# A change to a kernel

A Trainium2 kernel in raw Bass. Each change is traced through the code before it is run; then its result is given, and at the end why.

## The inputs

From the reference program:

~~~python
kernel_name = 'mk_recurrent_d2_jaxref_r8_ea5fa5'
~~~

The reference program's inputs, by name, type and shape:

~~~text
L0_attn_x: float32 [2, 512, 512]
L0_ffn_gate_w: float32 [512, 8]
L0_ffn_up_w: float32 [512, 1024]
L0_ffn_down_w: float32 [1024, 512]
L0_ffn_fc1_w: float32 [512, 256]
L0_ffn_fc2_w: float32 [256, 512]
L0_ffn_expert_w: float32 [256, 256]
L0_ffn_ln_gamma: float32 [512]
L0_ffn_ln_beta: float32 [512]
L1_attn_norm_w: float32 [512]
L1_attn_in_proj_w: float32 [18560, 512]
L1_attn_conv_w: float32 [10240, 4]
L1_attn_conv_b: float32 [10240]
L1_attn_dt_bias: float32 [128]
L1_attn_A_log: float32 [128]
L1_attn_Dp: float32 [128]
L1_attn_gnorm_w: float32 [8192]
L1_attn_out_proj_w: float32 [512, 8192]
L1_ffn_gate_q: int32 [1792, 512]
L1_ffn_gate_s: float32 [1792, 4]
L1_ffn_up_q: int32 [1792, 512]
L1_ffn_up_s: float32 [1792, 4]
L1_ffn_down_q: int32 [512, 1792]
L1_ffn_down_s: float32 [512, 14]
~~~

## The kernel

This version passes the check below. Parts that the changes do not touch are left out, as marked.

~~~python
from contextlib import ExitStack
import concourse.bass as bass
from concourse import mybir
F32 = mybir.dt.float32
U32 = mybir.dt.uint32
I32 = mybir.dt.int32
F32R = mybir.dt.float32r
ALU = mybir.AluOpType
ACT = mybir.ActivationFunctionType
P = 128
T = 1024
NT = T // P
D = 512
KD = D // P
NB = 2
SEQ = T // NB
TB = SEQ // P
# ... lines 18 to 24 left out
HEADS = 128
HP = 64
GROUPS = 8
NST = 128
HG = HEADS // GROUPS
CG = HG * HP
KC = CG // P
# ... lines 32 to 34 left out
KI = INT // P
# ... lines 36 to 38 left out
class Sems:
    def __init__(self, nc, ctx):
        self.nc, self.ctx = nc, ctx
    def __call__(self, name):
        return self.ctx.enter_context(self.nc.semaphore(name))
# ... lines 44 to 51 left out
    nc.tensor.matmul(dst, l_hi, r_hi, start=start, stop=False)
    nc.tensor.matmul(dst, l_hi, r_lo, start=False, stop=False)
    return nc.tensor.matmul(dst, l_lo, r_hi, start=False, stop=stop)
def layer0(nc, a, x1, x1_mv, ident, x1_dram, x1_stored, table):
    with ExitStack() as ctx:
        sem = Sems(nc, ctx)
        def sb(name, shape, dt=F32):
            return ctx.enter_context(nc.sbuf_tensor(name, shape, dt))
# ... lines 60 to 74 left out
        hid = xn
# ... lines 76 to 95 left out
        at = sb("at", [P, NT, 8], U32)
# ... lines 97 to 146 left out
        def _(sp):
# ... lines 148 to 172 left out
        def _(pe):
# ... lines 174 to 256 left out
        def _(act):
# ... lines 258 to 269 left out
            for n in range(NB):
# ... lines 271 to 302 left out
                for t in range(TB + 2):
                    g = n * TB + t
                    if t < TB:
# ... lines 306 to 310 left out
                        nc.scalar.activation(routed[:, t % 2, :], ps_a[:, i % 4, :], ACT.Copy,
                                             scale=rsum[:, g:g + 1]).then_inc(act_took, 1)
# ... lines 313 to 319 left out
        def _(dve):
# ... lines 321 to 345 left out
            for n in range(NB):
# ... lines 347 to 361 left out
                for t in range(TB):
# ... lines 363 to 369 left out
                    for j in range(1, TOPK):
                        add = nc.vector.scalar_tensor_tensor(mixed[:, t, :], shifted[:, g % 2, j, :], wexp[:, g, j:j + 1],
# ... lines 372 to 408 left out
        def _(pool):
# ... lines 410 to 430 left out
def layer1_inputs(nc, a, xn, mv, x1_stored, ident, ones, h_hi, h_lo, group_dram, acs_dram, g_dram):
    with ExitStack() as ctx:
        sem = Sems(nc, ctx)
        def sb(name, shape, dt=F32):
            return ctx.enter_context(nc.sbuf_tensor(name, shape, dt))
# ... lines 436 to 469 left out
        ps = ctx.enter_context(nc.psum_tensor("m_ps", [P, 8, 512], F32))
# ... lines 471 to 530 left out
        def pe_down(pe, i):
            m, first = i % KI, 4 if i < KI else 0
# ... lines 533 to 544 left out
        def pe_turn(src, first):
            for t in range(NT):
                mm = nc.tensor.transpose(ps[:, first + t // 4, (t % 4) * P:(t % 4 + 1) * P],
                                         src[:, t * P:(t + 1) * P], ident[:])
            mm.then_inc(turned, 1)
# ... lines 550 to 566 left out
        def act_out(act, j):
# ... lines 568 to 570 left out
            bank = j + 4 if j < TB else j - TB
# ... lines 572 to 579 left out
        def act_decay(act, n):
            for t in range(n * TB, (n + 1) * TB):
                act.wait_ge(acs_ready, t + 1)
                last = acs[:, (t + 1) * P - 1:(t + 1) * P]
# ... lines 584 to 668 left out
        def _(sp):
# ... lines 670 to 705 left out
        def _(pe):
# ... lines 707 to 760 left out
        def _(act):
# ... lines 762 to 810 left out
        def _(dve):
# ... lines 812 to 821 left out
            nc.vector.tensor_scalar(meansq[:], meansq[:], EPS, None, ALU.add).then_inc(meansq_ready, 1)
# ... lines 823 to 836 left out
            for m in range(KI):
# ... lines 838 to 841 left out
                for n in range(NB):
                    dve.wait_ge(silu_ready[n], m + 1)
                    nc.vector.tensor_tensor(gated[:, 0, :] if n == 0 else inner1[:, m, :], gated[:, n, :],
                                            ps[:, 2 * n + 1, :], ALU.mult).then_inc(inner_ready[n], 1)
                    if n == 0:
                        dve_in_lo(dve, m)
                if m == 0:
                    for n in range(NB):
                        dve.wait_ge(dt_proj, n + 1)
                        nc.vector.tensor_scalar(v[:, n, :], ps[:, 4 + n, :], dtb[:, 0:1], None,
                                                ALU.add).then_inc(v_ready, 1)
# ... lines 853 to 864 left out
        def _(pool):
# ... lines 866 to 887 left out
            for i in range(KI, 2 * KI):
                rest_down(i)
# ... lines 890 to 910 stand in the diff
        def sb(name, shape, dt=F32):
            return ctx.enter_context(nc.sbuf_tensor(name, shape, dt))
        mask = sb("s_mask", [P, P])
        par = sb("s_par", [P, 2, 66])
        steps = sb("s_steps", [P, 2, 3, TB, HG])
        cdecay = sb("s_cdecay", [P, 2, 2, HG])
        skip4 = sb("s_skip4", [P, 2, KC])
        w_raw = sb("s_w_raw", [P, 2, 2 * KD * P])
        w_hi = sb("s_w_hi", [P, 2, 2 * KD * P], F32R)
        w_lo = sb("s_w_lo", [P, 2, 2 * KD * P], F32R)
        wo_raw = sb("s_wo_raw", [P, 2, D])
# ... lines 922 to 928 stand in the diff
        hid = sb("s_hid", [P, KC, SEQ])
        gate = sb("s_gate", [P, KC, SEQ])
        b_l = sb("s_b_l", [P, 2, TB - 1, NST])
        cbt = sb("s_cbt", [P, 2, TB, P])
        hdt = sb("s_hdt", [P, 2, TB, P])
        hdd = sb("s_hdd", [P, 2, TB - 1, P])
        state = sb("s_state", [P, 2, TB - 1, P])
# ... lines 936 to 943 stand in the diff
        ssq = sb("s_ssq", [P, SEQ])
        meansq = sb("s_meansq", [P, TB])
        rms = sb("s_rms", [P, TB])
        rrms = sb("s_rrms", [P, TB])
        ps = ctx.enter_context(nc.psum_tensor("s_ps", [P, BANKS, 512], F32))
        ps_o = ctx.enter_context(nc.psum_tensor("s_ps_o", [P, TB, 512], F32))
        mask_loaded = sem("s_mask_loaded")
        par_loaded = [sem(f"s_par_loaded{b}") for b in range(2)]
        w_loaded = [sem(f"s_w_loaded{b}") for b in range(2)]
# ... lines 953 to 959 stand in the diff
        op_took = sem("s_op_took")
        w_hi_ready = sem("s_w_hi_ready")
# ... lines 962 to 964 left out
        skip_ready = sem("s_skip_ready")
        tap_ready = sem("s_tap_ready")
        conv_chain = sem("s_conv_chain")
        th_ready = sem("s_th_ready")
        tile_ready = sem("s_tile_ready")
        tg_ready = sem("s_tg_ready")
        state_chain = sem("s_state_chain")
        diff_ready = sem("s_diff_ready")
# ... lines 973 to 979 stand in the diff
        sq_ready = sem("s_sq_ready")
        ssq_ready = sem("s_ssq_ready")
        rms_ready = sem("s_rms_ready")
        rrms_ready = sem("s_rrms_ready")
        back = [sem(f"s_back{n}") for n in range(NB)]
# ... lines 985 to 987 left out
        class Unit:
# ... lines 989 to 991 left out
            def ahead(self, n):
                if n == 1:
                    return Unit(self.g + self.b, 1 - self.b, first=not self.scans)
                return self if n == 0 else Unit(self.g - 1 + self.b, 1 - self.b)
            def at(self, per, i):
                return self.u * per + i + 1
# ... lines 998 to 1019 stand in the diff
            return [c for c in range(NLOAD) if LOADS[c] == ("HG", k) or k == BC_SLOT and LOADS[c][0] == "BC"]
        def loads_at_start(k):
            return loads_of(k) if k == 0 else [LOADS.index(("HG", k))] if k == BC_SLOT else []
        def loads_ahead(k):
            return [c for c in loads_of(k + 1) if c not in loads_at_start(k + 1)] if k + 1 < KC else []
        def conv_tile(v, i):
            j = CONVS[i]
            return bT[:, v.b, :] if j == 0 else cT[:, v.b, :] if j == 1 else hid[:, j - 2, :]
        def channel_tile_before(un, k):
# ... lines 1029 to 1039 stand in the diff
            else:
                sp.wait_ge(out_ready, TB)
# ... lines 1042 to 1056 stand in the diff
                sp.wait_ge(out_ready, t + 1)
                sp.dma_start(out[:, t, :], acc[:, t, :]).then_inc(out_stored, 16)
        def sp_params(sp, v, wait):
            if wait is not None:
                sp.wait_ge(y_hi_ready, wait)
                sp.wait_ge(y_lo_ready, wait)
# ... lines 1063 to 1065 left out
            sp.dma_start(steps[:, v.b].rearrange("p s t h -> p s (t h)"),
                         src[:, :, v.b * TB * HG:(v.b + 1) * TB * HG]).then_inc(par_loaded[v.b], 16)
# ... lines 1068 to 1071 left out
        def sp_load(sp, v, c, free=True):
            slot, _ = load_slot(v, c)
# ... lines 1074 to 1077 left out
        def sp_rows(sp, v, k, free=True):
            for h in (2 * k, 2 * k + 1):
                if free:
                    sp.wait_ge(diff_ready, v.u * HG + h - 3)
                    sp.wait_ge(scale_ready, v.u * HG + h - 3)
                sp.dma_start(rows[:, h % 4, :], acs_dram[bass.ds(v.g * HG + h, 1), v.b * SEQ:(v.b + 1) * SEQ]
                             .to_broadcast((P, SEQ))).then_inc(rows_loaded[h % 4], 16)
        def sp_unit(sp, un):
# ... lines 1086 to 1088 left out
            for k in range(KC):
# ... lines 1090 to 1094 left out
                job = ("T", *divmod(k + 2, KC))
# ... lines 1096 to 1109 left out
        def pe_project(pe, v, c, half, dst, kind):
            slot, _ = load_slot(v, c)
            pe.wait_ge(w_hi_ready, v.at(NLOAD, c))
            pe.wait_ge(w_lo_ready, v.at(NLOAD, c))
            cols = slice(v.b * SEQ, (v.b + 1) * SEQ)
            for k in range(KD):
                at = slice((half * KD + k) * P, (half * KD + k + 1) * P)
                mm = three_passes(nc, dst, w_hi[:, slot, at], w_lo[:, slot, at], h_hi[:, k, cols], h_lo[:, k, cols],
# ... lines 1118 to 1124 stand in the diff
            mm.then_inc(done["CB"], 1)
        def pe_bt(pe, v, dst):
            for i in range(TB - 1):
                c = slice(i * P, (i + 1) * P)
                mm = nc.tensor.transpose(dst[:, c], bT[:, v.b, c], ident[:])
            mm.then_inc(done["BT"], 1)
        def pe_turn(pe, v, k, dst):
            pe.wait_ge(tile_ready, v.at(NCONV, CONVS.index(2 + k)))
            for i in range(TB):
                c = slice(i * P, (i + 1) * P)
                mm = nc.tensor.transpose(dst[:, c], hid[:, k, c], ident[:])
            mm.then_inc(done["T"], 1)
        def pe_state(pe, v, k, dst):
            pe.wait_ge(took["BT"], v.at(1, 0))
            pe.wait_ge(took["T"], v.at(KC, k))
            for i in range(TB - 1):
                mm = nc.tensor.matmul(dst[:, i * P:(i + 1) * P], b_l[:, v.b, i, :], hdd[:, k % 2, i, :],
                                      start=True, stop=True)
            mm.then_inc(done["ST"], 1)
        def pe_op(pe, v, k, tiles):
            if tiles[0] == 0:
                for s in (wo_hi_ready, wo_lo_ready, y_hi_ready, y_lo_ready):
                    pe.wait_ge(s, v.at(KC, k))
            for t in tiles:
                c = slice(t * P, (t + 1) * P)
                mm = three_passes(nc, ps_o[:, t, :], y_hi[:, k % 2, c], y_lo[:, k % 2, c], wo_hi[:, k % 2, :],
                                  wo_lo[:, k % 2, :], k == 0, k == KC - 1)
            if tiles[-1] == TB - 1:
                mm.then_inc(op_done, 1)
        def pe_ssq(pe, v, dst):
            pe.wait_ge(ssq_ready, v.at(KC - 1, KC - 2))
# ... lines 1156 to 1213 stand in the diff
            if not (first and c < 2):
                act_done(act, v, c - 2)
            nc.scalar.activation(w_hi[:, slot, :], w_raw[:, slot, :], ACT.Copy).then_inc(w_hi_ready, 1)
# ... lines 1217 to 1223 stand in the diff
            for h in (2 * k, 2 * k + 1):
                act.wait_ge(rows_loaded[h % 4], 16 * (v.u * (HG // 4) + h // 4 + 1))
                for i in range(TB):
                    c = slice(i * P, (i + 1) * P)
                    ins = nc.scalar.activation(lm[:, h % 4, c], rows[:, h % 4, c], ACT.Relu,
                                               bias=steps[:, v.b, 2, i, h:h + 1], scale=-1.0)
                ins.then_inc(diff_ready, 1)
        def act_exps(act, v, k):
            for h in (2 * k, 2 * k + 1):
                act.wait_ge(diff_ready, v.at(HG, h))
                nc.scalar.activation(lm[:, h % 4, :], lm[:, h % 4, :], ACT.Exp, scale=-1.0).then_inc(exp_ready, 1)
        def act_scale(act, v, k, first=False):
            if not first:
                act.wait_ge(took["OFF"], v.u * KC + k - 1)
            for h in (2 * k, 2 * k + 1):
                e = h % 2
                nc.scalar.activation(scale[e * HP:(e + 1) * HP, k % 2, :], rows[e * HP:(e + 1) * HP, h % 4, P:],
                                     ACT.Exp).then_inc(scale_ready, 1)
        def act_tap(act, v, i, src):
            j = CONVS[i]
            act.wait_ge(done["H"], v.at(NCONV, i))
            act.wait_ge(par_loaded[v.b], 48 * (v.g + 1))
            if not v.first or i >= 2:
                act.wait_ge(tile_ready, v.u * NCONV + i - 1)
# ... lines 1248 to 1256 stand in the diff
                act.wait_ge(took["G"], v.u * KC + k)
            nc.scalar.activation(tg[:], src, ACT.Tanh, scale=0.5).then_inc(tg_ready, 1)
        def act_y(act, un, k):
# ... lines 1260 to 1273 stand in the diff
                act.wait_ge(op_done, un.u * KC + k - 1)
            nc.scalar.activation(wo_hi[:, k % 2, :], wo_raw[:, k % 2, :], ACT.Copy).then_inc(wo_hi_ready, 1)
        def act_rms(act, v):
            act.wait_ge(ssq_took, v.at(1, 0))
# ... lines 1278 to 1284 stand in the diff
                two_on = (un.ahead(job[1]), job[2]) if exists(un, job) else None
                b_and_c = k == BC_SLOT and not un.last
                if tile:
                    act_tap(act, *tile)
# ... lines 1289 to 1328 stand in the diff
                if k >= 2 or not v.first:
                    dve.wait_ge(done["OFF"], v.u * KC + k - 1)
                nc.vector.tensor_copy(state[:, k % 2, 0, :], src[:, 0:P]).then_inc(state_chain, 1)
# ... lines 1332 to 1338 left out
            ins.then_inc(state_chain if c == 1 else took["ST"], 1)
        def dve_turn(dve, v, k, src):
            dve.wait_ge(done["T"], v.at(KC, k))
            pair = slice(2 * k, 2 * k + 2)
            by_head = src.rearrange("p (c h e) -> p c h e", c=TB, h=2)
            nc.vector.tensor_tensor(hdd[:, k % 2].rearrange("p c (h e) -> p c h e", h=2), by_head[:, 0:TB - 1],
                                    steps[:, v.b, 1, 0:TB - 1, pair].unsqueeze(3).to_broadcast((P, TB - 1, 2, HP)),
                                    ALU.mult)
# ... lines 1347 to 1356 stand in the diff
                dve.wait_ge(tap_ready, v.at(NCONV, i))
            else:
                dve.wait_ge(conv_chain, (v.u * NCONV + i) * 2 + d - 1)
# ... lines 1360 to 1373 stand in the diff
            nc.vector.tensor_tensor(cbt[:, v.b], src.rearrange("p (c i) -> p c i", c=TB),
                                    mask[:].unsqueeze(1).to_broadcast((P, TB, P)), ALU.mult).then_inc(took["CB"], 1)
        def dve_bt(dve, v, src):
            dve.wait_ge(done["BT"], v.at(1, 0))
            nc.vector.tensor_copy(b_l[:, v.b].rearrange("p c n -> p (c n)"), src[:, 0:3 * P]).then_inc(took["BT"], 1)
        def dve_skip(dve, v):
# ... lines 1380 to 1387 stand in the diff
            dve.wait_ge(ssq_done, v.at(1, 0))
            nc.vector.tensor_scalar(meansq[:], src[:, 3 * P:3 * P + TB], 1.0 / CG, 256 * EPS, ALU.mult,
                                    ALU.add).then_inc(ssq_took, 1)
        def dve_out(dve, v):
            dve.wait_ge(rms_ready, v.at(1, 0))
            nc.vector.reciprocal(rrms[:], rms[:]).then_inc(rrms_ready, 1)
            dve.wait_ge(rrms_ready, v.at(1, 0))
            dve.wait_ge(op_done, v.at(KC, KC - 1))
# ... lines 1396 to 1466 stand in the diff
            for t in range(TB, NT):
                dve_total(dve, t)
        def pool_w(pool, v, c):
            slot, _ = load_slot(v, c)
            pool.wait_ge(w_hi_ready, v.at(NLOAD, c))
            nc.gpsimd.tensor_tensor(w_lo[:, slot, :], w_raw[:, slot, :], w_hi[:, slot, :].bitcast(F32),
                                    ALU.subtract).then_inc(w_lo_ready, 1)
        def pool_sum(pool, un, k):
            pool.wait_ge(sq_ready, un.at(KC, k))
            if k > 1:
                pool.wait_ge(ssq_ready, un.u * (KC - 1) + k - 1)
            elif not un.first:
# ... lines 1479 to 1514 stand in the diff
            with eng.Fori(0, GROUPS - 1) as g:
                unit(eng, Unit(g, 1))
                unit(eng, Unit(g + 1, 0))
            unit(eng, Unit(GROUPS - 1, 1, last=True))
            if end:
                end(eng)
        with nc.Block() as block:
            @block.sync
            def _(sp):
                schedule(sp, sp_unit, sp_last)
            @block.tensor
            def _(pe):
                schedule(pe, pe_unit, pe_last)
            @block.scalar
            def _(act):
                schedule(act, act_unit, lambda e: act_rms(e, Unit(GROUPS - 1, 1)))
            @block.vector
            def _(dve):
                schedule(dve, dve_unit, dve_last)
            @block.gpsimd
            def _(pool):
                schedule(pool, pool_unit, None)
def program(nc, a, out):
    with ExitStack() as ctx:
        def sb(name, shape, dt=F32):
            return ctx.enter_context(nc.sbuf_tensor(name, shape, dt))
# ... lines 1541 to 1546 left out
        g_dram = dram("g_dram", [P, NT, D])
# ... lines 1548 to 1577 left out
def kernel(**inputs):
# ... lines 1579 to 1606 left out
    par = []
# ... lines 1608 to 1626 left out
~~~

## The check

Each version is built for the chip and then run in the instruction-level simulator with its race detector on. The run must end, and the outputs must be finite and agree with the reference within bounds. A version can fail by a data race, a semaphore race, a deadlock, NaN or inf, wrong values, a read of memory that it has not written, or a refusal by the build. The simulator fills memory that was never written with NaN and refuses most reads of bytes that still belong to an earlier tile.

## Change 1, to the kernel above

~~~diff
--- before.py
+++ after.py
@@ -890,21 +890,26 @@
 BC_SLOT = 2
 LOADS = [("HG", k) for k in range(BC_SLOT)] + [("BC", 0)] + [("HG", k) for k in range(BC_SLOT, KC)]
 NLOAD = len(LOADS)
-CONVS = [2 + k for k in range(BC_SLOT)] + [0, 1] + [2 + k for k in range(BC_SLOT, KC)]
+CONVS = [2 + k for k in range(BC_SLOT)] + [1, 0] + [2 + k for k in range(BC_SLOT, KC)]
 NCONV = len(CONVS)
+C_AT, B_AT = CONVS.index(1), CONVS.index(0)
 def slot_jobs(k):
     def ahead(i):
         return i // KC, i % KC
-    jobs = [("ST", *ahead(k + 1)), ("DIAG", 0, k), ("OFF", 0, k), ("T", *ahead(k + 2))]
+    before, after = ("Y", "X") if k < BC_SLOT else ("X", "Y")
+    jobs = [("C", ("OFF", 0, k)), ("B", ("DIAG", 0, k)), ("C", ("ST", *ahead(k + 1)))]
+    if k == 5:
+        jobs += [(before, ("CB", 1, 0))]
+    if k == 6:
+        jobs += [(before, ("BT", 1, 0))]
+    jobs += [("C", ("T", *ahead(k + 2)))]
     if k == BC_SLOT:
-        jobs += [("H", 1, CONVS.index(0)), ("H", 1, CONVS.index(1))]
-    if k == 5:
-        jobs += [("CB", 1, 0), ("BT", 1, 0)]
-    return jobs + [("G", 1, k), ("H", 1, CONVS.index(2 + k))]
-JOBS = [job for k in range(KC) for job in slot_jobs(k)]
+        jobs += [("Y", ("H", 1, C_AT)), ("X", ("H", 1, B_AT))]
+    return jobs + [("C" if k == BC_SLOT else before, ("G", 1, k)), (after, ("H", 1, CONVS.index(2 + k)))]
+JOBS = [job for k in range(KC) for _, job in slot_jobs(k)]
+ROLE = {job: role for k in range(KC) for role, job in slot_jobs(k)}
 PER = {"ST": KC, "DIAG": KC, "OFF": KC, "H": NCONV, "T": KC, "G": KC, "CB": 1, "BT": 1}
 BANKS = 4
-assert len(JOBS) % BANKS == 0
 def mixer(nc, a, acc, ident, ones, h_hi, h_lo, group_dram, acs_dram, x1_dram, g_dram, out):
     with ExitStack() as ctx:
         sem = Sems(nc, ctx)
@@ -922,7 +927,6 @@
         wo_hi = sb("s_wo_hi", [P, 2, D], F32R)
         wo_lo = sb("s_wo_lo", [P, 2, D], F32R)
         cv = sb("s_cv", [P, 2, SEQ])
-        th = sb("s_th", [P, 2, SEQ])
         tg = sb("s_tg", [P, SEQ])
         bT = sb("s_bT", [P, 2, SEQ])
         cT = sb("s_cT", [P, 2, SEQ])
@@ -936,8 +940,7 @@
         rows = sb("s_rows", [P, 4, SEQ])
         lm = sb("s_lm", [P, 4, SEQ])
         scale = sb("s_scale", [P, 2, 3 * P])
-        ysum = sb("s_ysum", [P, 2, SEQ])
-        yoff = sb("s_yoff", [P, 2, 3 * P])
+        yoff = sb("s_yoff", [P, 3 * P])
         y_hi = sb("s_y_hi", [P, 2, SEQ], F32R)
         y_lo = sb("s_y_lo", [P, 2, SEQ], F32R)
         sq = sb("s_sq", [P, 2, SEQ])
@@ -953,7 +956,7 @@
         wo_loaded = [sem(f"s_wo_loaded{b}") for b in range(2)]
         rows_loaded = [sem(f"s_rows_loaded{i}") for i in range(4)]
         done = {kind: sem(f"s_{kind.lower()}_done") for kind in PER}
-        took = {kind: sem(f"s_{kind.lower()}_took") for kind in PER}
+        took = {kind: sem(f"s_{kind.lower()}_took") for kind in PER if kind != "DIAG"}
         ssq_done = sem("s_ssq_done")
         ssq_took = sem("s_ssq_took")
         op_done = sem("s_op_done")
@@ -973,7 +976,7 @@
         exp_ready = sem("s_exp_ready")
         scale_ready = sem("s_scale_ready")
         m_ready = sem("s_m_ready")
-        pool_chain = sem("s_pool_chain")
+        y_chain = sem("s_y_chain")
         y_ready = sem("s_y_ready")
         y_hi_ready = sem("s_y_hi_ready")
         y_lo_ready = sem("s_y_lo_ready")
@@ -998,22 +1001,25 @@
         def exists(un, job):
             return not un.last if job[1] else un.scans
         def bank_free(pe, un, job):
-            pos, owner = JOBS.index(job) - BANKS, un
+            pos, owner = JOBS.index(job) - 1, un
             while True:
                 if pos < 0:
                     if not owner.scans:
                         return
-                    pos, owner = pos + len(JOBS), before(un)
-                if exists(owner, JOBS[pos]):
+                    pos, owner = pos + len(JOBS), before(owner)
+                if bank_of(owner, JOBS[pos]) == bank_of(un, job) and exists(owner, JOBS[pos]):
                     kind, ahead, i = JOBS[pos]
                     u = (un.u if owner is un else un.u - 1) + ahead
-                    pe.wait_ge(took[kind], u * PER[kind] + i + 1)
+                    pe.wait_ge(freed[kind], u * PER[kind] + i + 1)
                     return
-                pos -= BANKS
+                pos -= 1
         def before(un):
             return Unit(-1, 1) if un.first else un.ahead(-1)
-        def bank(job):
-            return ps[:, JOBS.index(job) % BANKS, :]
+        freed = {**took, "DIAG": y_lo_ready, "H": tile_ready}
+        def bank_of(un, job):
+            return {"B": 0, "C": 1, "X": 2 + un.b, "Y": 3 - un.b}[ROLE[job]]
+        def bank(un, job):
+            return ps[:, bank_of(un, job), :]
         def load_slot(v, c):
             return (v.b + c) % 2, NLOAD * v.g + (NLOAD * v.b + c) // 2 + 1
         def loads_of(k):
@@ -1029,11 +1035,12 @@
             if not (un.scans if k == 0 else not un.last):
                 return None
             i = CONVS.index(2 + (k - 1) % KC)
-            return un.ahead(1 if k else 0), i, bank(("H", 1, i))
+            return un.ahead(1 if k else 0), i, bank(un if k else before(un), ("H", 1, i))
         UNITS = NB * GROUPS
         x1_b = w_raw[:].rearrange("p b (h d) -> p (b h) d", d=D)
+        g_b = w_lo[:].rearrange("p b (h d) -> p (b h) d", d=D).bitcast(F32)
         def ffn_b(t):
-            return (cv if t % TB < 2 else th)[:, t % 2, :]
+            return g_b[:, t % TB, :]
         def sp_back(sp, n):
             if n == 0:
                 sp.wait_ge(w_lo_ready, UNITS * NLOAD)
@@ -1042,15 +1049,14 @@
             sp.dma_start(x1_b, x1_dram[:, n * TB:(n + 1) * TB, :]).then_inc(back[n], 16)
             if n == 0:
                 sp.wait_ge(tile_ready, UNITS * NCONV)
-            sp.dma_start(cv[:], g_dram[:, n * TB:n * TB + 2, :]).then_inc(back[n], 16)
-            sp.dma_start(th[:], g_dram[:, n * TB + 2:(n + 1) * TB, :]).then_inc(back[n], 16)
+            sp.dma_start(g_b, g_dram[:, n * TB:(n + 1) * TB, :]).then_inc(back[n], 16)
         def product(eng, tensor_tensor, t):
             eng.wait_ge(op_took, (UNITS - NB + t // TB) * TB + t % TB + 1)
-            eng.wait_ge(back[t // TB], 48)
+            eng.wait_ge(back[t // TB], 32)
             tensor_tensor(acc[:, t, :], acc[:, t, :], ffn_b(t), ALU.mult).then_inc(product_ready, 1)
         def dve_total(dve, t):
             dve.wait_ge(product_ready, t + 1)
-            dve.wait_ge(back[t // TB], 48)
+            dve.wait_ge(back[t // TB], 32)
             nc.vector.tensor_tensor(acc[:, t, :], acc[:, t, :], x1_b[:, t % TB, :], ALU.add).then_inc(out_ready, 1)
         def sp_out(sp, tiles):
             for t in tiles:
@@ -1118,7 +1124,7 @@
                                   k == 0, k == KD - 1)
             mm.then_inc(done[kind], 1)
         def pe_cb(pe, v, dst):
-            pe.wait_ge(tile_ready, v.at(NCONV, CONVS.index(1)))
+            pe.wait_ge(tile_ready, v.at(NCONV, B_AT))
             for i in range(TB):
                 c = slice(i * P, (i + 1) * P)
                 mm = nc.tensor.matmul(dst[:, c], bT[:, v.b, c], cT[:, v.b, c], start=True, stop=True)
@@ -1156,58 +1162,63 @@
             for t in range(TB):
                 mm = nc.tensor.matmul(dst[:, 3 * P + t:3 * P + t + 1], ssq[:, t * P:(t + 1) * P], ones[:, 0:1], start=True, stop=True)
             mm.then_inc(ssq_done, 1)
+        def pe_diag(pe, v, k, dst):
+            pe.wait_ge(m_ready, v.at(HG, 2 * k + 1))
+            pe.wait_ge(took["T"], v.at(KC, k))
+            for j in range(TB):
+                c = slice(j * P, (j + 1) * P)
+                for e in range(2):
+                    mm = nc.tensor.matmul(dst[e * HP:(e + 1) * HP, c], hdt[:, k % 2, j, e * HP:(e + 1) * HP],
+                                          lm[:, (2 * k + e) % 4, c], start=True, stop=True)
+            mm.then_inc(done["DIAG"], 1)
+        def pe_off(pe, v, k, dst):
+            pe.wait_ge(took["ST"], v.at(KC, k))
+            for j in range(TB - 1):
+                mm = nc.tensor.matmul(dst[:, j * P:(j + 1) * P], state[:, k % 2, j, :],
+                                      cT[:, v.b, (j + 1) * P:(j + 2) * P], start=True, stop=True)
+            mm.then_inc(done["OFF"], 1)
         def pe_unit(pe, un):
             prev = before(un)
             for k in range(KC):
                 done_pair = (un, k - 1) if k else (prev, KC - 1)
-                for job in slot_jobs(k):
+                for _, job in slot_jobs(k):
                     kind, n, i = job
-                    if exists(un, job):
-                        v = un.ahead(n)
-                        dst = bank(job)
-                        bank_free(pe, un, job)
-                        if kind == "CB":
-                            pe_cb(pe, v, dst)
-                        elif kind == "BT":
-                            pe_bt(pe, v, dst)
-                        elif kind == "ST":
-                            pe_state(pe, v, i, dst)
-                        elif kind == "T":
-                            pe_turn(pe, v, i, dst)
-                        elif kind == "H":
-                            j = CONVS[i]
-                            c, half = (LOADS.index(("BC", 0)), j) if j < 2 else (LOADS.index(("HG", j - 2)), 0)
-                            pe_project(pe, v, c, half, dst, "H")
-                        elif kind == "G":
-                            pe_project(pe, v, LOADS.index(("HG", i)), 1, dst, "G")
-                        elif kind == "DIAG":
-                            pe.wait_ge(m_ready, v.at(HG, 2 * k + 1))
-                            pe.wait_ge(took["T"], v.at(KC, k))
-                            for e in range(2):
-                                for j in range(TB):
-                                    c = slice(j * P, (j + 1) * P)
-                                    mm = nc.tensor.matmul(dst[e * HP:(e + 1) * HP, c],
-                                                          hdt[:, k % 2, j, e * HP:(e + 1) * HP],
-                                                          lm[:, (2 * k + e) % 4, c], start=True, stop=True)
-                            mm.then_inc(done["DIAG"], 1)
-                        else:
-                            if k == 0 and not un.first:
-                                pe_ssq(pe, prev, dst)
-                            pe.wait_ge(took["ST"], v.at(KC, k))
-                            for j in range(TB - 1):
-                                mm = nc.tensor.matmul(dst[:, j * P:(j + 1) * P], state[:, k % 2, j, :],
-                                                      cT[:, un.b, (j + 1) * P:(j + 2) * P], start=True, stop=True)
-                            mm.then_inc(done["OFF"], 1)
-                    if done_pair[0].scans and kind in ("DIAG", "OFF"):
-                        if kind == "DIAG" and done_pair[1] == 0 and not un.first:
+                    if kind == "T" and done_pair[0].scans:
+                        if done_pair[1] == 0 and not un.first:
                             pe.wait_ge(op_took, un.u * TB)
-                        pe_op(pe, *done_pair, (0, 1) if kind == "DIAG" else (2, 3))
+                        pe_op(pe, *done_pair, (0, 1))
+                        pe_op(pe, *done_pair, (2, 3))
+                    if not exists(un, job):
+                        continue
+                    v = un.ahead(n)
+                    dst = bank(un, job)
+                    bank_free(pe, un, job)
+                    if kind == "CB":
+                        pe_cb(pe, v, dst)
+                    elif kind == "BT":
+                        pe_bt(pe, v, dst)
+                    elif kind == "ST":
+                        if k == 0 and un.scans and not un.first:
+                            pe_ssq(pe, prev, dst)
+                        pe_state(pe, v, i, dst)
+                    elif kind == "T":
+                        pe_turn(pe, v, i, dst)
+                    elif kind == "H":
+                        j = CONVS[i]
+                        c, half = (LOADS.index(("BC", 0)), j) if j < 2 else (LOADS.index(("HG", j - 2)), 0)
+                        pe_project(pe, v, c, half, dst, "H")
+                    elif kind == "G":
+                        pe_project(pe, v, LOADS.index(("HG", i)), 1, dst, "G")
+                    elif kind == "DIAG":
+                        pe_diag(pe, v, k, dst)
+                    else:
+                        pe_off(pe, v, k, dst)
         def pe_last(pe):
             v = Unit(GROUPS - 1, 1)
             pe_op(pe, v, KC - 1, (0, 1))
             pe_op(pe, v, KC - 1, (2, 3))
             pe.wait_ge(took["OFF"], v.at(KC, KC - 1))
-            pe_ssq(pe, v, ps[:, 0, :])
+            pe_ssq(pe, v, bank(v, ("OFF", 0, KC - 1)))
         def act_w(act, v, c, first=False):
             slot, n = load_slot(v, c)
             act.wait_ge(w_loaded[slot], 16 * n)
@@ -1217,7 +1228,7 @@
         def act_done(eng, v, c):
             u = v.u if c >= 0 else v.u - 1
             kind, k = LOADS[c % NLOAD]
-            eng.wait_ge(done["H"], u * NCONV + CONVS.index(1 if kind == "BC" else 2 + k) + 1)
+            eng.wait_ge(done["H"], u * NCONV + (B_AT if kind == "BC" else CONVS.index(2 + k)) + 1)
         def act_diff(act, v, k, first=False):
             if not first:
                 act.wait_ge(done["DIAG"], v.u * KC + k - 1)
@@ -1248,9 +1259,9 @@
             nc.scalar.activation(cv[:, i % 2, :], src, ACT.Identity,
                                  bias=par[:, v.b, 40 + j:41 + j],
                                  scale=par[:, v.b, 4 * j + 3:4 * j + 4]).then_inc(tap_ready, 1)
-        def act_tanh(act, v, i):
+        def act_tanh(act, v, i, th):
             act.wait_ge(took["H"], v.at(NCONV, i))
-            nc.scalar.activation(th[:, i % 2, :], cv[:, i % 2, :], ACT.Tanh, scale=0.5).then_inc(th_ready, 1)
+            nc.scalar.activation(th, cv[:, i % 2, :], ACT.Tanh, scale=0.5).then_inc(th_ready, 1)
         def act_gate(act, v, k, src):
             act.wait_ge(done["G"], v.at(KC, k))
             if not v.first or k:
@@ -1260,14 +1271,14 @@
             act.wait_ge(y_ready, un.at(KC, k))
             if not (un.first and k < 2):
                 act.wait_ge(op_done, un.u * KC + k - 1)
-            nc.scalar.activation(y_hi[:, k % 2, :], ysum[:, k % 2, :], ACT.Copy,
+            nc.scalar.activation(y_hi[:, k % 2, :], bank(un, ("DIAG", 0, k)), ACT.Copy,
                                  scale=par[:, un.b, 58 + k:59 + k]).then_inc(y_hi_ready, 1)
         def act_sq(act, un, k):
             if k >= 2:
                 act.wait_ge(ssq_ready, un.u * (KC - 1) + max(k - 2, 1))
             elif not un.first:
                 act.wait_ge(ssq_ready, un.u * (KC - 1))
-            nc.scalar.activation(sq[:, k % 2, :], ysum[:, k % 2, :], ACT.Square).then_inc(sq_ready, 1)
+            nc.scalar.activation(sq[:, k % 2, :], bank(un, ("DIAG", 0, k)), ACT.Square).then_inc(sq_ready, 1)
         def act_wo(act, un, k):
             act.wait_ge(wo_loaded[k % 2], 16 * (un.u * (KC // 2) + k // 2 + 1))
             if not (un.first and k < 2):
@@ -1278,7 +1289,6 @@
             nc.scalar.activation(rms[:], meansq[:], ACT.Sqrt).then_inc(rms_ready, 1)
         def act_unit(act, un):
             v = un.ahead(1)
-            b_at, c_at = CONVS.index(0), CONVS.index(1)
             for k in range(KC):
                 tile = channel_tile_before(un, k)
                 job = ("T", *divmod(k + 2, KC))
@@ -1289,40 +1299,34 @@
                 if not un.last:
                     for c in loads_at_start(k):
                         act_w(act, v, c, not un.scans)
-                if not un.scans and not b_and_c:
-                    for c in loads_ahead(k):
-                        act_w(act, v, c, not un.scans)
+                    if not b_and_c:
+                        for c in loads_ahead(k):
+                            act_w(act, v, c, not un.scans)
+                if un.scans:
+                    act_wo(act, un, k)
                 if two_on:
                     act_diff(act, *two_on, not un.scans)
+                    act_scale(act, *two_on, not un.scans)
                 if tile:
-                    act_tanh(act, *tile[:2])
+                    act_tanh(act, *tile)
                 if k == 0 and un.scans and not un.first:
                     act_rms(act, un.ahead(-1))
                 if two_on:
                     act_exps(act, *two_on)
-                    act_scale(act, *two_on, not un.scans)
+                if un.scans:
+                    act_y(act, un, k)
+                    act_sq(act, un, k)
                 if b_and_c:
-                    act_tap(act, v, b_at, bank(("H", 1, b_at)))
-                if un.scans:
-                    act_wo(act, un, k)
-                if k == 0 and not un.last:
-                    act_gate(act, v, k, bank(("G", 1, k)))
-                if un.scans and not un.last and not b_and_c:
+                    c_bank, b_bank = bank(un, ("H", 1, C_AT)), bank(un, ("H", 1, B_AT))
+                    act_tap(act, v, C_AT, c_bank)
+                    act_tap(act, v, B_AT, b_bank)
+                    act_tanh(act, v, C_AT, c_bank)
+                if not un.last:
+                    act_gate(act, v, k, bank(un, ("G", 1, k)))
+                if b_and_c:
+                    act_tanh(act, v, B_AT, b_bank)
                     for c in loads_ahead(k):
                         act_w(act, v, c, not un.scans)
-                if un.scans:
-                    act_y(act, un, k)
-                if b_and_c:
-                    act_tap(act, v, c_at, bank(("H", 1, c_at)))
-                    act_tanh(act, v, b_at)
-                if k and not un.last:
-                    act_gate(act, v, k, bank(("G", 1, k)))
-                if b_and_c:
-                    for c in loads_ahead(k):
-                        act_w(act, v, c, not un.scans)
-                    act_tanh(act, v, c_at)
-                if un.scans:
-                    act_sq(act, un, k)
         def dve_state(dve, v, k, src, c):
             if c == 0:
                 dve.wait_ge(done["ST"], v.at(KC, k))
@@ -1347,10 +1351,6 @@
             nc.vector.tensor_tensor(hdt[:, k % 2].rearrange("p c (h e) -> p c h e", h=2), by_head,
                                     steps[:, v.b, 0, :, pair].unsqueeze(3).to_broadcast((P, TB, 2, HP)),
                                     ALU.mult).then_inc(took["T"], 1)
-        def dve_m(dve, v, h):
-            dve.wait_ge(exp_ready, v.at(HG, h))
-            nc.vector.tensor_tensor(lm[:, h % 4, :], lm[:, h % 4, :], cbt[:, v.b].rearrange("p c i -> p (c i)"),
-                                    ALU.mult).then_inc(m_ready, 1)
         def dve_conv(dve, v, i, src, d):
             j = CONVS[i]
             if d == 1:
@@ -1360,14 +1360,12 @@
             dst = cv[:, i % 2, d:]
             nc.vector.scalar_tensor_tensor(dst, src[:, 0:SEQ - d], par[:, v.b, 4 * j + 3 - d:4 * j + 4 - d],
                                            dst, ALU.mult, ALU.add).then_inc(conv_chain if d < 3 else took["H"], 1)
-        def dve_silu(dve, v, i):
+        def dve_silu(dve, v, i, th):
             dve.wait_ge(th_ready, v.at(NCONV, i))
-            nc.vector.scalar_tensor_tensor(conv_tile(v, i), th[:, i % 2, :], 1.0, cv[:, i % 2, :], ALU.add,
+            nc.vector.scalar_tensor_tensor(conv_tile(v, i), th, 1.0, cv[:, i % 2, :], ALU.add,
                                            ALU.mult).then_inc(tile_ready, 1)
         def dve_gate(dve, v, k, src):
             dve.wait_ge(tg_ready, v.at(KC, k))
-            if not v.first:
-                dve.wait_ge(y_ready, (v.u - 1) * KC + k + 1)
             nc.vector.scalar_tensor_tensor(gate[:, k, :], tg[:], 1.0, src, ALU.add, ALU.mult).then_inc(took["G"], 1)
         def dve_cb(dve, v, src):
             dve.wait_ge(done["CB"], v.at(1, 0))
@@ -1380,8 +1378,8 @@
             dve.wait_ge(par_loaded[v.b], 48 * (v.g + 1))
             nc.vector.tensor_scalar(skip4[:, v.b], par[:, v.b, 50:58], 4.0, None, ALU.mult).then_inc(skip_ready, 1)
         def dve_y_lo(dve, un, k):
-            dve.wait_ge(y_hi_ready, un.at(KC, k))
-            nc.vector.scalar_tensor_tensor(y_lo[:, k % 2, :], ysum[:, k % 2, :], par[:, un.b, 58 + k:59 + k],
+            dve.wait_ge(sq_ready, un.at(KC, k))
+            nc.vector.scalar_tensor_tensor(y_lo[:, k % 2, :], bank(un, ("DIAG", 0, k)), par[:, un.b, 58 + k:59 + k],
                                            y_hi[:, k % 2, :].bitcast(F32), ALU.mult,
                                            ALU.subtract).then_inc(y_lo_ready, 1)
         def dve_ssq(dve, v, src):
@@ -1396,71 +1394,85 @@
             for t in range(TB):
                 nc.vector.scalar_tensor_tensor(acc[:, v.b * TB + t, :], ps_o[:, t, :], rrms[:, t:t + 1],
                                                acc[:, v.b * TB + t, :], ALU.mult, ALU.add).then_inc(op_took, 1)
-        def dve_y(dve, un, k):
-            dve.wait_ge(done["DIAG"], un.at(KC, k))
-            if not (un.first and k < 2):
-                dve.wait_ge(sq_ready, un.u * KC + k - 1)
-                dve.wait_ge(y_lo_ready, un.u * KC + k - 1)
-            dve.wait_ge(skip_ready, un.at(1, 0))
-            nc.vector.scalar_tensor_tensor(ysum[:, k % 2, :], hid[:, k, :], skip4[:, un.b, k:k + 1],
-                                           bank(("DIAG", 0, k)), ALU.mult, ALU.add).then_inc(took["DIAG"], 1)
+        def dve_yoff(dve, un, k):
             dve.wait_ge(done["OFF"], un.at(KC, k))
             dve.wait_ge(scale_ready, un.at(HG, 2 * k + 1))
-            if k == 0 and not un.first:
-                dve_ssq(dve, un.ahead(-1), bank(("OFF", 0, 0)))
-            nc.vector.tensor_tensor(yoff[:, k % 2, :], bank(("OFF", 0, k))[:, 0:3 * P], scale[:, k % 2, :],
+            nc.vector.tensor_tensor(yoff[:], bank(un, ("OFF", 0, k))[:, 0:3 * P], scale[:, k % 2, :],
                                     ALU.mult).then_inc(took["OFF"], 1)
+        def dve_y_skip(dve, un, k):
+            y = bank(un, ("DIAG", 0, k))
+            dve.wait_ge(done["DIAG"], un.at(KC, k))
+            dve.wait_ge(skip_ready, un.at(1, 0))
+            nc.vector.scalar_tensor_tensor(y, hid[:, k, :], skip4[:, un.b, k:k + 1], y, ALU.mult,
+                                           ALU.add).then_inc(y_chain, 1)
+        def dve_y_carried(dve, un, k):
+            y = bank(un, ("DIAG", 0, k))[:, P:]
+            dve.wait_ge(y_chain, (un.u * KC + k) * 2 + 1)
+            dve.wait_ge(took["OFF"], un.at(KC, k))
+            nc.vector.tensor_tensor(y, y, yoff[:], ALU.add).then_inc(y_chain, 1)
+        def dve_y_gated(dve, un, k):
+            y = bank(un, ("DIAG", 0, k))
+            dve.wait_ge(y_chain, (un.u * KC + k) * 2 + 2)
+            nc.vector.tensor_tensor(y, y, gate[:, k, :], ALU.mult).then_inc(y_ready, 1)
         def dve_unit(dve, un):
             v = un.ahead(1)
-            b_at, c_at = CONVS.index(0), CONVS.index(1)
             if not un.scans:
                 dve.wait_ge(mask_loaded, 16)
             for k in range(KC):
                 st_job, turn_job = ("ST", *divmod(k + 1, KC)), ("T", *divmod(k + 2, KC))
                 tile = channel_tile_before(un, k)
-                for c in range(TB - 1):
-                    if exists(un, st_job):
-                        after = un.ahead(st_job[1]), st_job[2]
-                        if c < 2:
-                            dve_m(dve, after[0], 2 * after[1] + c)
-                        dve_state(dve, *after, bank(st_job), c)
-                    if tile:
-                        dve_conv(dve, *tile, c + 1)
+                st = (un.ahead(st_job[1]), st_job[2], bank(un, st_job)) if exists(un, st_job) else None
                 if un.scans:
-                    dve_y(dve, un, k)
+                    dve_yoff(dve, un, k)
                 if tile:
-                    dve_silu(dve, *tile[:2])
+                    dve_conv(dve, *tile, 1)
+                    dve_conv(dve, *tile, 2)
+                if st:
+                    dve_state(dve, *st, 0)
+                    if k == 0 and un.scans and not un.first:
+                        dve_ssq(dve, un.ahead(-1), st[2])
+                if un.scans:
+                    dve_y_skip(dve, un, k)
+                if st:
+                    dve_state(dve, *st, 1)
+                if tile:
+                    dve_conv(dve, *tile, 3)
+                if st:
+                    dve_state(dve, *st, 2)
+                if k == 5 and not un.last:
+                    dve_cb(dve, v, bank(un, ("CB", 1, 0)))
+                if k == 6 and not un.last:
+                    dve_bt(dve, v, bank(un, ("BT", 1, 0)))
+                if un.scans:
+                    dve_y_carried(dve, un, k)
+                    dve_y_gated(dve, un, k)
+                if tile:
+                    dve_silu(dve, *tile)
+                if exists(un, turn_job):
+                    dve_turn(dve, un.ahead(turn_job[1]), turn_job[2], bank(un, turn_job))
+                if k == 3 and not un.last:
+                    dve_skip(dve, v)
                 if k == 0 and un.scans and not un.first:
                     dve_out(dve, un.ahead(-1))
-                if exists(un, turn_job):
-                    dve_turn(dve, un.ahead(turn_job[1]), turn_job[2], bank(turn_job))
-                if not un.last:
-                    if k == 5:
-                        dve_cb(dve, v, bank(("CB", 1, 0)))
-                        dve_bt(dve, v, bank(("BT", 1, 0)))
-                    if k == 3:
-                        dve_skip(dve, v)
+                if un.scans:
+                    dve_y_lo(dve, un, k)
                 if k == BC_SLOT and not un.last:
+                    c_bank, b_bank = bank(un, ("H", 1, C_AT)), bank(un, ("H", 1, B_AT))
                     for d in (1, 2, 3):
-                        dve_conv(dve, v, b_at, bank(("H", 1, b_at)), d)
-                    if un.scans:
-                        dve_y_lo(dve, un, k)
-                    dve_conv(dve, v, c_at, bank(("H", 1, c_at)), 1)
-                    dve_silu(dve, v, b_at)
-                    dve_conv(dve, v, c_at, bank(("H", 1, c_at)), 2)
-                    dve_gate(dve, v, k, bank(("G", 1, k)))
-                    dve_conv(dve, v, c_at, bank(("H", 1, c_at)), 3)
-                    dve_silu(dve, v, c_at)
-                else:
-                    if not un.last:
-                        dve_gate(dve, v, k, bank(("G", 1, k)))
-                    if un.scans:
-                        dve_y_lo(dve, un, k)
-                    if un.last and 3 <= k < 3 + TB:
-                        dve_total(dve, k - 3)
+                        dve_conv(dve, v, C_AT, c_bank, d)
+                    dve_conv(dve, v, B_AT, b_bank, 1)
+                    dve_silu(dve, v, C_AT, c_bank)
+                    dve_conv(dve, v, B_AT, b_bank, 2)
+                    dve_gate(dve, v, k, bank(un, ("G", 1, k)))
+                    dve_conv(dve, v, B_AT, b_bank, 3)
+                    dve_silu(dve, v, B_AT, b_bank)
+                elif not un.last:
+                    dve_gate(dve, v, k, bank(un, ("G", 1, k)))
+                if un.last and 3 <= k < 3 + TB:
+                    dve_total(dve, k - 3)
         def dve_last(dve):
             v = Unit(GROUPS - 1, 1)
-            dve_ssq(dve, v, ps[:, 0, :])
+            dve_ssq(dve, v, bank(v, ("OFF", 0, KC - 1)))
             dve_out(dve, v)
             for t in range(TB, NT):
                 product(dve, nc.vector.tensor_tensor, t)
@@ -1479,36 +1491,38 @@
                 pool.wait_ge(ssq_done, un.u)
             nc.gpsimd.tensor_tensor(ssq[:], sq[:, 0, :] if k == 1 else ssq[:], sq[:, k % 2, :],
                                     ALU.add).then_inc(ssq_ready, 1)
-        def pool_y(pool, un, k):
-            pool.wait_ge(took["OFF"], un.at(KC, k))
-            nc.gpsimd.tensor_tensor(ysum[:, k % 2, P:], ysum[:, k % 2, P:], yoff[:, k % 2, :],
-                                    ALU.add).then_inc(pool_chain, 1)
-            pool.wait_ge(pool_chain, un.at(KC, k))
-            nc.gpsimd.tensor_tensor(ysum[:, k % 2, :], ysum[:, k % 2, :], gate[:, k, :],
-                                    ALU.mult).then_inc(y_ready, 1)
+        def pool_m(pool, v, k):
+            pool.wait_ge(took["CB"], v.at(1, 0))
+            for h in (2 * k, 2 * k + 1):
+                pool.wait_ge(exp_ready, v.at(HG, h))
+                nc.gpsimd.tensor_tensor(lm[:, h % 4, :], lm[:, h % 4, :], cbt[:, v.b].rearrange("p c i -> p (c i)"),
+                                        ALU.mult).then_inc(m_ready, 1)
+        def pool_wo(pool, un, k):
             pool.wait_ge(wo_hi_ready, un.at(KC, k))
             nc.gpsimd.tensor_tensor(wo_lo[:, k % 2, :], wo_raw[:, k % 2, :], wo_hi[:, k % 2, :].bitcast(F32),
                                     ALU.subtract).then_inc(wo_lo_ready, 1)
         def pool_unit(pool, un):
             v = un.ahead(1)
             for k in range(KC):
-                if un.scans:
-                    if k > 1:
-                        pool_sum(pool, un, k - 1)
-                    elif k == 0 and not un.first:
-                        pool_sum(pool, un.ahead(-1), KC - 1)
+                job = ("ST", *divmod(k + 1, KC))
+                b_and_c = k == BC_SLOT and not un.last
+                if exists(un, job):
+                    pool_m(pool, un.ahead(job[1]), job[2])
                 if not un.last:
                     for c in loads_at_start(k):
                         pool_w(pool, v, c)
+                    if not b_and_c:
+                        for c in loads_ahead(k):
+                            pool_w(pool, v, c)
                 if un.scans:
-                    pool_y(pool, un, k)
-                if not un.last:
+                    pool_wo(pool, un, k)
+                    if k:
+                        pool_sum(pool, un, k)
+                if b_and_c:
                     for c in loads_ahead(k):
                         pool_w(pool, v, c)
-                elif 2 <= k < 2 + TB:
+                if un.last and 2 <= k < 2 + TB:
                     product(pool, nc.gpsimd.tensor_tensor, k - 2)
-            if un.last:
-                pool_sum(pool, un, KC - 1)
         def schedule(eng, unit, end):
             unit(eng, Unit(-1, 1))
             unit(eng, Unit(0, 0, first=True))
~~~

### Trace

1. Hunks in order.
   - `CONVS` swaps C and B (`C_AT`=2, `B_AT`=3). `slot_jobs` is reordered and carries roles.
   - `th` and `ysum` go, and `yoff` becomes single. `took["DIAG"]` goes; `y_chain` replaces `pool_chain`.
   - `bank_free`, `freed` and `bank_of` replace rotating banks with roles: B=0, C=1, X=2+b, Y=3-b.
   - `ffn_b` moves to `w_lo`, and `back` waits become 32.
   - PE order changes, with ssq placed beside ST.
   - Tanh, y and y_lo work in PSUM. The y sums move to DVE and m moves to Pool.
   - The ACT, DVE and Pool unit schedules are rewritten.

2. Do role banks keep live data apart? Take b=0, so X=2 and Y=3.
   - The previous unit has b=1 and put its slot 7 H in Y=3-1=2. `channel_tile_before` at k=0 uses `bank(before(un), ...)`, also 2.
   - Slot 0 puts G in Y=3, then H in X=2. Slot 1 does the same.
   - Slot 2 puts C in 3, B in 2, G in bank 1 and H4 in 3. Slots 3 to 7 put G in 2 and H in 3.
   - Every reader asks `bank` with the same unit and job, so names agree.

3. Does `bank_free` find the last user?
   - H0 in unit u walks back to the prior unit's slot 7 H. It waits `tile_ready` at `(u-1+1)*10+9+1`, raised by slot 0's silu.
   - G0 in bank 3 finds the prior G7 in X=2+1=3 and waits `took["G"]`.
   - OFF 0 finds ("T",1,1) in bank 1 and waits `took["T"]` at u*8+2.
   - In unit -1, DIAG and OFF do not exist. DIAG 0 of unit 0 falls through and returns at `if not owner.scans`.
   - OFF 3 waits for G2, and G2 waits for `took["T"]` of channel 4. The search goes back one unit at most, so `un.u - 1` is right.

4. Bank 0: PE DIAG, then DVE `dve_y_skip` after `done["DIAG"]`.
   - `dve_y_carried` waits `(u*8+k)*2+1` and gated waits +2. With two increments per slot these are exact.
   - `act_y` waits `y_ready`; `act_sq` follows on ACT. `dve_y_lo` waits `sq_ready`, so two engines never read the bank together.
   - The next DIAG waits `y_lo_ready`.
   - The Trainium skill ("PSUM — Partial Sum Buffer") forbids two PSUM tensor inputs to one Vector instruction and demands 4-byte writes. Each new Vector instruction has one PSUM input and one SBUF input, in fp32.

5. Tanh into the H bank.
   - `act_tanh` waits `took["H"]`, raised by d=3, the last reader of `src`. `dve_silu` waits `th_ready`, and its other tensor input is `cv` in SBUF.
   - `tile_ready` then frees the bank. ACT and DVE alternate on it, with no overlap.

6. Slot 2 by hand.
   - PE: H2 into Y; H3 into X after tile 1's `tile_ready`; G2 into bank 1; H4 into Y after C's silu.
   - ACT: tap C, tap B (needs tile 1 complete), tanh C, gate, tanh B, load c=4.
   - DVE: conv C 1-3, conv B 1, silu C, conv B 2, gate, conv B 3, silu B. Silu C needs tanh C, which needs tap B, which needs H3 and tile 1; all come earlier.
   - Gate needs G2, which needs `took["T"]` from the earlier turn and c=3 from the start of the slot. Tanh B comes after gate on ACT, and conv B 3 after gate on DVE. No cycle.
   - `conv_chain`: C makes 5 and 6, B makes 7 and 8; B's d=2 waits 3*2+1=7.
   - `tile_ready` rises in the order 1, 2, 3, then 4 in slot 3. `act_done` for BC uses `B_AT`, the later half. `pe_cb` waits `B_AT`, covering both tiles.

7. Ordinary slot k, is there a cycle?
   - ACT `act_diff` for k+2 waits DIAG k. That needs m of k (Pool slot k-1, from exps in slot k-2) and `y_lo` of k-1.
   - `act_scale` waits `took["OFF"]` of k, and `dve_yoff` is DVE's first work. Its scale came in slot k-2.
   - DVE state needs ST k+1, which needs OFF k taken and turn k+1 from slot k-1.
   - PE's op for k-1 needs `y_hi`, `y_lo` and `wo_lo` from slot k-1.
   - `act_y` needs op k-2, done in slot k-1. Pool's sum needs this slot's sq, which needs no later Pool work. The chain advances.

8. Slots 5 and 6.
   - CB goes to X after G4, BT to X after G5. DVE takes CB before y_carried; PE issues CB before the op of k-1, with no dependence on this slot's y.
   - `pool_m` for the next unit's channel 0 comes in slot 7 and waits `took["CB"]`. Reuse of `cbt` follows the old DIAGs, which waited for m.

9. Slot 0 with ssq.
   - `pe_ssq` writes columns 384..387 of bank 1 after OFF is taken, then ST writes 0..383. A later start clears bits, not data, per the PSUM page.
   - `dve_ssq` comes before state c=2 raises `took["ST"]`, so T cannot overwrite it.
   - `act_rms` follows tanh, and `dve_out` waits for rms and op 7, issued in slot 0 before T. Slot 1's first op waits `op_took` at u*4.
   - Sum 7 now runs in slot 7. At k=1 Pool waits `ssq_done` at u before rewriting ssq. At the tail, `pe_last` waits the final OFF before using bank 1, and DVE names the same bank.

10. Removed waits.
    - `dve_gate` lost its `y_ready` wait. The reader is now `dve_y_gated`, earlier on DVE, and `dve_y_lo` between them waits `sq_ready`, which implies `y_ready`.
    - `y_hi` reuse waits op k-2, and `y_lo` inherits that through `sq_ready`. `sq[k%2]` waits sum k-2.
    - Single `yoff`: the previous reader is y_carried, whose `y_chain` increment gated waited for.
    - Does y_gated see gate 7 in the last unit, where no G follows? Many DVE instructions and self-waits lie between. A self-wait on a DVE instruction issued after gate 7 covers that write.
    - DIAG's loop swap changes no result: each product is start and stop, in its own columns and partitions.

11. The tail.
    - `g_b` views `w_lo` as [128,4,512]. The DMA follows `tile_ready` at 160, so every H is finished and, in PE order, every G.
    - The second half waits `out_ready` 4, after the totals that waited for the products. Two DMAs of 16 give 32.
    - Is SP blocked at 160 while ACT needs `wo` for slot 0? The call place and the wo load are in left-out lines; the printed lines show no cycle.

12. Weighing. SBUF shrinks and PSUM stays at 4+4 banks. The riskiest access is the in-place work on bank 0 with ACT and DVE readers. It is closed by `dve.wait_ge(sq_ready, ...)` and `freed` mapping DIAG to `y_lo_ready`. The remaining doubt is the unseen SP order. No fault was found, so a pass is the forecast.

Verdict before the run: it passes the check (chance of passing: 84 in 100).

### Result

The version passed the check. It also gave the right result on a Trainium2 chip.

## Why change 1 passed

A near version failed with a data race:

~~~text
PsumBankConflict: PSUM bank conflict (core 0): DVE READ(s_ps) and the earlier PE WRITE(s_ps) both use PSUM bank 1, partitions 0-31, and nothing orders them: the earlier instruction is PE instruction #2408 and engine DVE is only synchronized with PE instructions through #2405.
Prior Instruction I-5845 :  PE Matmult out=[dt.float32@s_ps_set+768:[[2048, 128], [1, 128]]] in=[dt.float32@s_hdd_set+640:[[768, 128], [1, 128]], dt.float32@s_b_l_set+640:[[768, 128], [1, 128]]] start_tensor_calc=True stop_tensor_calc=True tile_size=(128, 128) tile_position=(0, 0)  update:S[s_st_done]++1
[cut]
~~~

From that version to this one:

~~~diff
--- before.py
+++ after.py
@@ -1429,7 +1429,7 @@
                     dve_conv(dve, *tile, 2)
                 if st:
+                    dve_state(dve, *st, 0)
                     if k == 0 and un.scans and not un.first:
                         dve_ssq(dve, un.ahead(-1), st[2])
-                    dve_state(dve, *st, 0)
                 if un.scans:
                     dve_y_skip(dve, un, k)
~~~

The easiest place to break was bank 1 in slot 0. PE issues `pe_ssq(pe, prev, dst)` and then `pe_state` into the same "C" bank. The sums use columns 384 to 387 and the state products use 0 to 383, but disjoint columns do not help: by the PSUM skill page, two engines on one bank and quadrant conflict at any address.

`dve_ssq` waits only for `ssq_done`, which PE raises before its three state matmuls. What keeps the read safe is that `dve_state(dve, *st, 0)` stands first on DVE. Its `dve.wait_ge(done["ST"], v.at(KC, k))` covers the last of those matmuls. The next PE writer of the bank, T, waits for `took["ST"]`, raised by state copy c=2, after the sums are read.

The near version put `dve_ssq` ahead of that call. Its message has a DVE read of bank 1 against PE #2408, which updates `s_st_done`, with DVE synchronized only through #2405. The three-instruction gap equals `TB - 1` state matmuls, so #2405 is likely the last ssq matmul. The message does not name the DVE instruction; `dve_ssq` is the likely one.

The trace in hindsight. The forecast was right, but its reasons closed this risk only in part. Step 9 came closest: it placed `dve_ssq` before the copy that lets T in, and noted that clearing bits keeps the data. It did not ask whether DVE reads while PE still writes the state products, and did not quote the `done["ST"]` wait. Step 12 then ranked bank 0 as riskiest. Step 11 rested on left-out lines for SP's order; the pass settles that doubt for the version run.

To carry over. When two PE results share a PSUM bank and quadrant and PE writes the second without waiting for the first's reader, check that this reader has waited for the last PE write of the second, not merely for its own columns' semaphore.
